# A change to a kernel

A Trainium2 kernel in Tile. Each change is traced through the code before it is run; then its result is given, and at the end why.

## The inputs

From the reference program:

~~~python
kernel_name = 'mk_conv_attn_hybrid_d2_conv_nhwc96_b0d37e'
~~~

The reference program's inputs, by name, type and shape:

~~~text
x: float32 [4, 64, 64, 96]
L0_conv_ln_gamma: float32 [96]
L0_conv_ln_beta: float32 [96]
L0_conv_W_in: float32 [96, 4896]
L0_conv_b_in: float32 [4896]
L0_conv_W_out: float32 [96, 96]
L0_conv_b_out: float32 [96]
L1_attn_Wqkv: float32 [96, 288]
L1_attn_bqkv: float32 [288]
L1_attn_Wff: float32 [96, 96]
L1_attn_bff: float32 [96]
L1_ffn_W1: float32 [384, 96]
L1_ffn_b1: float32 [384]
L1_ffn_W2: float32 [96, 384]
L1_ffn_b2: float32 [96]
~~~

## The kernel

This version passes the check below.

~~~python
from contextlib import ExitStack
import concourse.bass as bass
import concourse.tile as tile
from concourse import mybir
from concourse.masks import make_identity
from concourse._compat import with_exitstack
F32 = mybir.dt.float32
F32R = mybir.dt.float32r
F16 = mybir.dt.float16
F8 = mybir.dt.float8e5
AF = mybir.ActivationFunctionType
ALU = mybir.AluOpType
AX = mybir.AxisListType
P = 128
B, H, W, C = 4, 64, 64, 96
L = H * W
S = 16
CA = C + 1
J = 4
TC = P * J
NCH = L // TC
N = B * NCH
NCG = C // 32
NSH = S // 4
NT = NCG * NSH
G = 32
GR = C // G
HEADS = 6
D = C // HEADS
HID = 4 * C
NK = HID // P
A0, B0, C0 = 3 * C, 3 * C + C * S, 3 * C + 2 * C * S
FRONT = -22
GN0, GN_EVERY = 22, 6
FFN0 = 15
XBUFS = 2 * NCH + 5
DRAIN_EVERY = 2
@with_exitstack
def conv_attn_hybrid_kernel(
    ctx: ExitStack,
    tc: tile.TileContext,
    x: bass.AP,
    ln_gamma: bass.AP,
    ln_beta: bass.AP,
    w_in: bass.AP,
    b_in: bass.AP,
    w_out: bass.AP,
    b_out: bass.AP,
    wqkv: bass.AP,
    bqkv: bass.AP,
    wff: bass.AP,
    bff: bass.AP,
    w1: bass.AP,
    b1: bass.AP,
    w2: bass.AP,
    b2: bass.AP,
    out: bass.AP,
):
    nc = tc.nc
    PSUM = bass.MemoryType.PSUM
    ctx.enter_context(tc.manual_schedule())
    const = ctx.enter_context(tc.tile_pool(name="const", bufs=1))
    big = ctx.enter_context(tc.tile_pool(name="big", bufs=2))
    work = ctx.enter_context(tc.tile_pool(name="work", bufs=2))
    small = ctx.enter_context(tc.tile_pool(name="small", bufs=4))
    psum = ctx.enter_context(tc.tile_pool(name="psum", bufs=1, space=PSUM))
    BANKS = {"A": 2, "B": 1, "C": 1, "Y": 1, "M": 2, "G": 1}
    def bank(tag, shape, name):
        return psum.tile(shape, F32, tag=tag, name=name, bufs=BANKS[tag])
    x_v = x.rearrange("b h w c -> b (h w c)").rearrange(
        "b (i j p c) -> b i p j c", i=NCH, p=P, j=J
    )
    out_v = out.rearrange("b h w c -> b (h w c)").rearrange(
        "b (i j p c) -> b i p j c", i=NCH, p=P, j=J
    )
    xt = {}
    def load_x(b, i):
        t = big.tile([P, J, C], F32, tag="x", name=f"x_{b}_{i}", bufs=XBUFS)
        nc.sync.dma_start(t, x_v[b, i])
        xt[b, i] = t
    for i in range(NCH):
        load_x(0, i)
    gam = const.tile([C, 1], F32, name="gam")
    nc.scalar.dma_start(gam, ln_gamma.unsqueeze(1))
    bet = const.tile([C, 1], F32, name="bet")
    nc.scalar.dma_start(bet, ln_beta.unsqueeze(1))
    raw0 = big.tile([C, A0], F32, tag="x", name="raw0", bufs=XBUFS)
    nc.scalar.dma_start(raw0, w_in[:, 0:A0])
    raws, brows = {}, {}
    for k, c0 in enumerate((B0, A0, C0)):
        for cg in range(NCG):
            t = big.tile([C, 32 * S], F32, tag="xat", name=f"raw{k}{cg}", bufs=NCH + 2)
            n0 = c0 + cg * 32 * S
            nc.scalar.dma_start(t, w_in[:, n0 : n0 + 32 * S])
            raws[k, cg] = t
        brows[k] = work.tile([NCG, 32 * S], F32, tag="ch", name=f"brow{k}", bufs=6)
        nc.scalar.dma_start(
            brows[k], b_in[c0 : c0 + C * S].rearrange("(g n) -> g n", g=NCG)
        )
    b_dug = const.tile([C, 3], F32, name="b_dug")
    for k in range(3):
        nc.scalar.dma_start(b_dug[:, k : k + 1], b_in[k * C : (k + 1) * C].unsqueeze(1))
    ident = const.tile([P, P], F32, name="ident")
    make_identity(nc, ident)
    ones = const.tile([P, P], F32, name="ones")
    nc.gpsimd.memset(ones, 1.0)
    def blocks(name, heads, width, value):
        t = const.tile([C, heads, width], F32, name=name)
        nc.gpsimd.memset(t, value)
        nc.gpsimd.affine_select(
            out=t, in_=t, compare_op=ALU.is_ge, fill=0.0, base=0,
            pattern=[[-width, heads], [0, width]], channel_multiplier=1,
        )
        nc.gpsimd.affine_select(
            out=t, in_=t, compare_op=ALU.is_ge, fill=0.0, base=width - 1,
            pattern=[[width, heads], [0, width]], channel_multiplier=-1,
        )
        return t.rearrange("p h d -> p (h d)")
    third = blocks("third", G, GR, 1.0 / GR)
    mhalf = const.tile([P, J], F32, name="mhalf")
    nc.gpsimd.memset(mhalf, -0.5)
    def split_high(dst, src):
        nc.scalar.copy(dst[0:C, 0], src)
    def split_low(dst, src, engine):
        engine.tensor_tensor(dst[0:C, 1], src, dst[0:C, 0].bitcast(F32), ALU.subtract)
    def split_copies(dst):
        v = dst.bitcast(F32)
        nc.sync.dma_start(v[C:P, 0], v[64:C, 0])
        nc.sync.dma_start(v[C:P, 1], v[64:C, 1])
        nc.sync.dma_start(v[0:64, 2], v[0:64, 0])
        nc.sync.dma_start(v[64:P, 2], v[0:64, 1])
    def split_rows(xs, xl, lo):
        nc.sync.dma_start(xl[0:64, :].bitcast(F32), lo[0:64, :].bitcast(F32))
        nc.sync.dma_start(xl[64:P, :].bitcast(F32), lo[0:64, :].bitcast(F32))
        nc.sync.dma_start(xs[C:P, :].bitcast(F32), lo[64:C, :].bitcast(F32))
    def project(ps, wt, split):
        xs, xl = split
        for n, mv in enumerate((xs, xs, xl)):
            nc.tensor.matmul(ps, lhsT=wt[:, n], rhs=mv, start=(n == 0), stop=(n == 2))
    bets = const.tile([P, 2], F32R, name="bets")
    betl = const.tile([P, 2], F32R, name="betl")
    betlo = const.tile([C, 2], F32R, name="betlo")
    nc.scalar.copy(bets[0:C, :], bet.to_broadcast([C, 2]))
    nc.gpsimd.tensor_tensor(
        betlo, bet.to_broadcast([C, 2]), bets[0:C, :].bitcast(F32), ALU.subtract
    )
    split_rows(bets, betl, betlo)
    w_dug = const.tile([P, 3, 3 * C], F32R, name="w_dug")
    split_high(w_dug, raw0)
    split_low(w_dug, raw0, nc.gpsimd)
    split_copies(w_dug)
    w_bac = [const.tile([P, 3, NCG, NSH * P], F32R, name=f"w_{k}") for k in range(3)]
    b_bac = const.tile([P, 3, NCG, NSH], F32, name="b_bac")
    def cols(k, cg):
        return (
            w_bac[k][:, :, cg].rearrange("k n (s c) -> k n s c", s=S),
            raws[k, cg].rearrange("k (c s) -> k s c", s=S),
        )
    def high(k):
        for cg in range(NCG):
            split_high(*cols(k, cg))
    def low(k, engine):
        for cg in range(NCG):
            split_low(*cols(k, cg), engine)
        split_copies(w_bac[k].rearrange("k n g c -> k n (g c)"))
    def bias_dug():
        ps = bank("Y", [C, 3, 2], "dug_ps")
        for k in range(3):
            project(ps[:, k], w_dug[:, :, k * C : (k + 1) * C], (bets, betl))
        nc.vector.tensor_tensor(b_dug, b_dug, ps[:, :, 0], ALU.add)
    betd = []
    for nm, t in (("s", bets), ("l", betl)):
        m = const.tile([P, NCG, 4], F32R, name=f"betd_{nm}")
        nc.gpsimd.memset(m.bitcast(F32), 0.0)
        for cg in range(NCG):
            nc.gpsimd.tensor_copy(m[:, cg, cg : cg + 1], t[:, 0:1].bitcast(F32))
        betd.append(m)
    def bias(k):
        ps = bank("Y", [4, NSH * P], f"bias_ps{k}")
        for cg in range(NCG):
            for n, t in enumerate((betd[0], betd[0], betd[1])):
                nc.tensor.matmul(
                    ps, lhsT=t[:, cg, :], rhs=w_bac[k][:, n, cg],
                    start=(cg == 0 and n == 0), stop=(cg == NCG - 1 and n == 2),
                )
        row = work.tile([NCG, NSH * P], F32, tag="ch", name=f"bias{k}", bufs=6)
        nc.vector.tensor_tensor(
            row.rearrange("g (s c) -> g s c", s=S),
            ps[0:NCG].rearrange("g (s c) -> g s c", s=S),
            brows[k].rearrange("g (c s) -> g s c", s=S), ALU.add,
        )
        t_ps = bank("C", [P, NSH, NCG], f"biast_ps{k}")
        for sh in range(NSH):
            nc.tensor.transpose(
                t_ps[:, sh, :], row[:, sh * P : (sh + 1) * P], ident[:NCG, :NCG]
            )
        nc.vector.tensor_copy(b_bac[:, k], t_ps.rearrange("p h g -> p g h"))
    w_o = const.tile([CA, C], F32, name="w_o")
    nc.scalar.dma_start(w_o[0:C, :], w_out)
    nc.scalar.dma_start(w_o[C:CA, :], b_out.unsqueeze(0))
    w_qkv = const.tile([CA, 3 * C], F32, name="w_qkv")
    nc.scalar.dma_start(w_qkv[0:C, :], wqkv)
    nc.scalar.dma_start(w_qkv[C:CA, :], bqkv.unsqueeze(0))
    w_ff = const.tile([C, C], F32, name="w_ff")
    nc.scalar.dma_start(w_ff, wff)
    w_qt = const.tile([CA, CA], F32, name="w_qt")
    kvff = const.tile([CA, C], F32, name="kvff")
    nc.scalar.dma_start(kvff[C:CA, :], bff.unsqueeze(0))
    w1_q = const.tile([C, HID], F8, name="w1_q")
    w2_q = const.tile([P, NK, C], F8, name="w2_q")
    b1_q = const.tile([P, NK], F32, name="b1_q")
    b2_q = const.tile([P, C], F32, name="b2_q")
    w1_sb = big.tile([P, NK, C], F32, tag="x", name="w1_sb", bufs=XBUFS)
    nc.scalar.dma_start(w1_sb, w1.rearrange("(m p) k -> p m k", p=P))
    w2_sb = big.tile([C, HID], F32, tag="x", name="w2_sb", bufs=XBUFS)
    nc.scalar.dma_start(w2_sb, w2)
    b1_sb = big.tile([NK, P], F32, tag="x", name="b1_sb", bufs=XBUFS)
    nc.scalar.dma_start(b1_sb, b1.rearrange("(m p) -> m p", p=P))
    b2_sb = big.tile([P, C], F32, tag="x", name="b2_sb", bufs=XBUFS)
    nc.scalar.dma_start(b2_sb, b2.partition_broadcast(P))
    def weights_attention():
        nc.gpsimd.memset(w_qt[C:CA, :], 0.0)
        nc.gpsimd.memset(w_qt[C:CA, C:CA], 1.0)
        ps = bank("Y", [C, CA], "wq_ps")
        nc.tensor.transpose(ps, w_qkv[:, 0:C], ident[:CA, :CA])
        nc.vector.tensor_copy(w_qt[0:C, :], ps)
    def weights_ffn1():
        ps = bank("Y", [C, HID], "w1_ps")
        for m in range(NK):
            nc.tensor.transpose(ps[:, m * P : (m + 1) * P], w1_sb[:, m, :], ident)
        nc.vector.tensor_copy(w1_q, ps, saturate=False)
    def weights_ffn2():
        ps = bank("Y", [P, NK, C], "w2_ps")
        for m in range(NK):
            nc.tensor.transpose(ps[:, m, :], w2_sb[:, m * P : (m + 1) * P], ident[:C, :C])
        nc.vector.tensor_copy(w2_q, ps, saturate=False)
    def weights_bias():
        ps = bank("Y", [P, NK], "b1_ps")
        nc.tensor.transpose(ps, b1_sb, ident[:NK, :NK])
        b1_8 = small.tile([P, NK], F8, tag="b1_8", name="b1_8", bufs=1)
        nc.vector.tensor_copy(b1_8, ps, saturate=False)
        nc.vector.tensor_copy(b1_q, b1_8)
        b2_8 = small.tile([P, C], F8, tag="b2_8", name="b2_8", bufs=1)
        nc.vector.tensor_copy(b2_8, b2_sb, saturate=False)
        nc.vector.tensor_copy(b2_q, b2_8)
    yg = const.tile([CA, TC], F32, name="yg")
    nc.gpsimd.memset(yg[C:CA, :], 1.0)
    xa_t = []
    for r in range(2):
        t = const.tile([P, J, CA], F32, tag=f"xa{r}", name=f"xa{r}")
        nc.gpsimd.memset(t[:, :, C:CA], 1.0)
        xa_t.append(t)
    fold = const.tile([P, 32], F32, name="fold")
    hmask = []
    def late_constants():
        nc.gpsimd.tensor_tensor(fold, ident[:, 0:32], ident[:, 32:64], ALU.add)
        nc.gpsimd.tensor_tensor(fold, fold, ident[:, 64:96], ALU.add)
        nc.gpsimd.tensor_tensor(fold, fold, ident[:, 96:128], ALU.add)
        hmask.append(blocks("hmask", HEADS, D, D ** -0.5))
    gram_ps = bank("G", [CA, CA], "gram")
    nc.vector.memset(gram_ps, 0.0)
    def rsqrt(dst, var, eps):
        nc.gpsimd.tensor_scalar(dst, var, eps, None, ALU.add)
        nc.gpsimd.tensor_tensor(dst, dst, mhalf[:, : dst.shape[1]], ALU.pow)
    class LayerNorm:
        def __init__(self, eps, nm):
            self.eps, self.nm = eps, nm
        def stats(self, src):
            st = small.tile([P, J, 6], F32, tag="st", name=f"st_{self.nm}")
            self.mv = small.tile([P, J, 2], F32, tag="mv", name=f"mv_{self.nm}")
            for j in range(J):
                nc.vector.bn_stats(st[:, j, :], src[:, j, :])
            for j in range(J):
                nc.vector.bn_aggr(self.mv[:, j, :], st[:, j, :])
        def rstd(self):
            self.r = small.tile([P, J], F32, tag="rstd", name=f"rstd_{self.nm}")
            rsqrt(self.r, self.mv[:, :, 1], self.eps)
        def apply(self, dst, src):
            nmr = small.tile([P, J], F32, tag="nmr", name=f"nmr_{self.nm}")
            nc.vector.scalar_tensor_tensor(
                nmr, self.mv[:, :, 0], -1.0, self.r, ALU.mult, ALU.mult
            )
            for j in range(J):
                nc.scalar.activation(
                    dst[:, j, 0:C], src[:, j, :], AF.Identity,
                    bias=nmr[:, j : j + 1], scale=self.r[:, j : j + 1],
                )
        def apply_vector(self, dst, src):
            for j in range(J):
                nc.vector.tensor_scalar(
                    dst[:, j, 0:C], src[:, j, :], self.mv[:, j, 0:1], self.r[:, j : j + 1],
                    ALU.subtract, ALU.mult,
                )
    gn = {}
    def flat(t):
        return t.rearrange("p j c -> p (j c)")
    steps = {}
    def at(step, fn, *args):
        steps.setdefault(step, []).append((fn, args))
    class GroupNorm:
        def __init__(self, b):
            self.b = b
            self.mv = small.tile([C, 2], F32, tag="gmv", name=f"gmv_{b}", bufs=2)
        def transpose(self, n, tag):
            self.ps = bank(tag, [C, TC], f"gx_ps_{self.b}_{n}")
            for j in range(J):
                nc.tensor.transpose(
                    self.ps[:, j * P : (j + 1) * P], xt[self.b, n][:, j, :], ident
                )
        def stats(self, n):
            if n == 0:
                self.st = small.tile([C, NCH, 6], F32, tag="gst", name="gst_0", bufs=1)
            nc.vector.bn_stats(self.st[:, n, :], self.ps)
        def aggregate(self):
            nc.vector.bn_aggr(self.mv, self.st)
        def first(self):
            self.transpose(0, "B")
            t = small.tile([C, 1], F32, tag="gc", name=f"gc_{self.b}", bufs=2)
            nc.scalar.activation(self.ps, self.ps, AF.Copy, accum_out=t)
            self.c = small.tile([C, 1], F32, tag="gmc", name=f"gmc_{self.b}", bufs=2)
            nc.scalar.activation(self.c, t, AF.Copy, scale=-1.0 / TC)
            self.s = small.tile([C, 2, NCH], F32, tag="gsq", name=f"gsq_{self.b}", bufs=2)
        def sums(self, n):
            self.transpose(n, "B")
            for k, fn in enumerate((AF.Identity, AF.Square)):
                nc.scalar.activation(
                    self.ps, self.ps, fn, bias=self.c if k == 0 else 0.0,
                    accum_out=self.s[:, k, n : n + 1],
                )
        def moments(self):
            t = small.tile([C, 2], F32, tag="gt", name=f"gt_{self.b}", bufs=2)
            nc.vector.tensor_reduce(t, self.s, AX.X, ALU.add)
            nc.vector.tensor_scalar_mul(t, t, 1.0 / L)
            nc.vector.tensor_tensor(self.mv[:, 0:1], t[:, 0:1], self.c, ALU.subtract)
            nc.vector.tensor_tensor(t[:, 0:1], t[:, 0:1], t[:, 0:1], ALU.mult)
            nc.vector.tensor_tensor(self.mv[:, 1:2], t[:, 1:2], t[:, 0:1], ALU.subtract)
        def mean(self):
            ps = bank("M", [C, 2], f"gm_ps_{self.b}")
            nc.tensor.matmul(ps[:, 0:1], lhsT=third, rhs=self.mv[:, 0:1], start=True, stop=True)
            self.m = small.tile([C, 2], F32, tag="gm", name=f"gm_{self.b}", bufs=2)
            nc.vector.tensor_copy(self.m[:, 0:1], ps[:, 0:1])
            w = small.tile([C, 1], F32, tag="gw", name=f"gw_{self.b}", bufs=2)
            nc.vector.tensor_tensor(w, self.mv[:, 0:1], self.m[:, 0:1], ALU.subtract)
            nc.vector.scalar_tensor_tensor(
                w, w, w, self.mv[:, 1:2], ALU.mult, ALU.add
            )
            self.w = w
        def root(self):
            ps = bank("M", [C, 2], f"gv_ps_{self.b}")
            nc.tensor.matmul(ps[:, 0:1], lhsT=third, rhs=self.w, start=True, stop=True)
            v = small.tile([C, 1], F32, tag="gv", name=f"gv_{self.b}", bufs=2)
            nc.vector.tensor_scalar(v, ps[:, 0:1], 1e-5, None, ALU.add)
            nc.gpsimd.tensor_tensor(self.m[:, 1:2], v, mhalf[0:C, 0:1], ALU.pow)
        def diagonal(self):
            self.dg = small.tile([C, 2, C], F32, tag="gdg", name=f"gdg_{self.b}", bufs=1)
            for k in range(2):
                nc.scalar.activation(
                    self.dg[:, k, :], ident[0:C, 0:C], AF.Copy, scale=self.m[:, k : k + 1]
                )
        def spread(self):
            ps = bank("M", [P, 2, C], f"gmr_ps_{self.b}")
            nc.tensor.matmul(
                ps.rearrange("p k c -> p (k c)"), lhsT=ones[0:C, :],
                rhs=self.dg.rearrange("p k c -> p (k c)"), start=True, stop=True,
            )
            t = small.tile([P, 2, C], F32, tag="gmr", name=f"gmr_{self.b}", bufs=2)
            nc.scalar.copy(t, ps)
            gn[self.b] = [t[:, k, :].unsqueeze(1).to_broadcast([P, J, C]) for k in range(2)]
    def gn_first():
        q = GroupNorm(0)
        for n in range(NCH):
            q.transpose(n, "AM"[n % 2])
            q.stats(n)
        q.aggregate()
        q.mean()
        q.root()
        q.diagonal()
        q.spread()
    def group_norm(b, s0):
        q = {}
        def make():
            q["g"] = GroupNorm(b)
            q["g"].first()
        def call(name, *args):
            getattr(q["g"], name)(*args)
        at(s0 + GN0 - 6, make)
        for n in range(NCH):
            at(s0 + GN0 + GN_EVERY * n - 8, load_x, b, n)
            at(s0 + GN0 + GN_EVERY * n, call, "sums", n)
        e = s0 + GN0 + GN_EVERY * (NCH - 1) + 1
        for n, name in enumerate(("moments", "mean", "root", "diagonal", "spread")):
            at(e + n, call, name)
    split, rep, gate = {}, {}, {}
    def front(b, i, s0):
        nm = f"{b}_{i}"
        v, ln = {}, LayerNorm(1e-3, f"c_{nm}")
        def centre():
            v["t"] = big.tile([P, J, C], F32, tag="z", name=f"z_{nm}")
            nc.gpsimd.tensor_tensor(v["t"], xt[b, i], gn[b][0], ALU.subtract)
        def scale():
            nc.gpsimd.tensor_tensor(v["t"], v["t"], gn[b][1], ALU.mult)
        def transpose():
            v["ps"] = bank("M", [C, TC], f"xnt_ps_{nm}")
            for j in range(J):
                nc.tensor.transpose(v["ps"][:, j * P : (j + 1) * P], v["t"][:, j, :], ident)
        def high():
            v["xs"] = work.tile([P, TC], F32R, tag="xs", name=f"xs_{nm}")
            nc.scalar.activation(v["xs"][0:C, :], v["ps"], AF.Copy, scale=gam)
        def low():
            lo = work.tile([C, TC], F32R, tag="lo", name=f"lo_{nm}", bufs=1)
            v["xl"] = work.tile([P, TC], F32R, tag="xl", name=f"xl_{nm}")
            nc.vector.scalar_tensor_tensor(
                lo, v["ps"], gam, v["xs"][0:C, :].bitcast(F32), ALU.mult, ALU.subtract
            )
            split_rows(v["xs"], v["xl"], lo)
            split[b, i] = v["xs"], v["xl"]
        def copies(tag, src):
            for cg in range(NCG):
                t = work.tile([P, TC], F32, tag=tag, name=f"{tag}_{nm}_{cg}", bufs=5)
                for q in range(4):
                    nc.sync.dma_start(t[q * 32 : (q + 1) * 32, :], src[cg * 32 : (cg + 1) * 32, :])
                rep[tag, b, i, cg] = t
        def proj(k):
            ps = v["ps"] = bank("M", [C, TC], f"dug{k}_ps_{nm}")
            project(ps, w_dug[:, :, k * C : (k + 1) * C], split[b, i])
        def d_out():
            v["d"] = work.tile([C, TC], F32, tag="d", name=f"d_{nm}", bufs=1)
            nc.scalar.activation(v["d"], v["ps"], AF.Identity, bias=b_dug[:, 2:3])
            copies("d4", v["d"])
        def du_out():
            du = work.tile([C, TC], F32, tag="du", name=f"du_{nm}", bufs=1)
            nc.vector.scalar_tensor_tensor(
                du, v["ps"], b_dug[:, 0:1], v["d"], ALU.add, ALU.mult
            )
            copies("du4", du)
        def gate_out():
            gate[b, i] = work.tile([C, TC], F32, tag="gate", name=f"gate_{nm}")
            nc.scalar.activation(gate[b, i], v["ps"], AF.Sigmoid, bias=b_dug[:, 1:2])
        s = s0 + FRONT
        at(s, centre)
        at(s + 1, scale)
        at(s + 5, lambda: ln.stats(v["t"]))
        at(s + 6, ln.rstd)
        at(s + 7, lambda: ln.apply(v["t"], v["t"]))
        at(s + 10, transpose)
        at(s + 11, high)
        at(s + 11, low)
        at(s + 14, proj, 2)
        at(s + 15, d_out)
        at(s + 15, proj, 0)
        at(s + 16, du_out)
        at(s + 16, proj, 1)
        at(s + 17, gate_out)
    state = {}
    class Tile:
        def __init__(self, k):
            self.g, r = divmod(k, NT)
            self.sh, self.cg = divmod(r, NCG)
            self.b, self.i = divmod(self.g, NCH)
            self.nm = f"{self.b}_{self.i}_{self.sh}_{self.cg}"
            self.cols = slice(self.sh * P, (self.sh + 1) * P)
        def proj(self, tag, wt):
            ps = bank(tag, [P, TC], f"{tag}ps_{self.nm}")
            project(ps, wt[:, :, self.cg, self.cols], split[self.b, self.i])
            return ps
        def bias(self, k):
            return b_bac[:, k, self.cg, self.sh : self.sh + 1]
        def b_proj(self):
            self.b_ps = self.proj("B", w_bac[0])
        def b_copy(self):
            self.bu = work.tile([P, TC], F32, tag="bu", name=f"bu_{self.nm}", bufs=4)
            nc.scalar.activation(self.bu, self.b_ps, AF.Identity, bias=self.bias(0))
        def b_mul(self):
            nc.gpsimd.tensor_tensor(
                self.bu, self.bu, rep["du4", self.b, self.i, self.cg], ALU.mult
            )
        def a_proj(self):
            self.a_ps = self.proj("A", w_bac[1])
        def a_mul(self):
            nc.vector.scalar_tensor_tensor(
                self.a_ps, self.a_ps, self.bias(1), rep["d4", self.b, self.i, self.cg],
                ALU.add, ALU.mult,
            )
        def scan(self):
            self.h = work.tile([P, TC], F32, tag="h", name=f"h_{self.nm}", bufs=3)
            nc.vector.tensor_tensor_scan(
                self.h, self.a_ps, self.bu,
                0.0 if self.i == 0 else state[self.sh, self.cg], ALU.mult, ALU.add,
            )
        def keep(self):
            if self.i < NCH - 1:
                st = small.tile(
                    [P, 1], F32, tag=f"state{self.sh}{self.cg}", name=f"state_{self.nm}", bufs=2
                )
                nc.scalar.copy(st, self.h[:, TC - 1 : TC])
                state[self.sh, self.cg] = st
        def c_proj(self):
            self.c_ps = self.proj("C", w_bac[2])
        def c_mul(self):
            self.ch = work.tile([P, TC], F32, tag="ch", name=f"ch_{self.nm}", bufs=6)
            nc.vector.scalar_tensor_tensor(
                self.ch, self.c_ps, self.bias(2), self.h, ALU.add, ALU.mult
            )
    tiles = {}
    y_ps = {}
    def state_sum(b, i, sh):
        g = b * NCH + i
        if sh == 0:
            y_ps[g] = bank("Y", [C, TC], f"y_ps_{b}_{i}")
        for cg in range(NCG):
            nc.tensor.matmul(
                y_ps[g][cg * 32 : (cg + 1) * 32, :], lhsT=fold,
                rhs=tiles.pop(g * NT + NCG * sh + cg).ch,
                start=(sh == 0), stop=(sh == NSH - 1),
                tile_position=(0, 32 * cg), skip_group_check=True,
            )
    xat = {}
    def tail(b, i, s0):
        nm = f"{b}_{i}"
        v, ln = {}, LayerNorm(1e-5, f"a_{nm}")
        t, xa = xt[b, i], xa_t[i % 2]
        def gated():
            nc.vector.tensor_tensor(
                yg[0:C, :], y_ps.pop(b * NCH + i), gate.pop((b, i)), ALU.mult
            )
        def project_out():
            ps = v["ps"] = bank("M", [P, J, C], f"o_ps_{nm}")
            for j in range(J):
                nc.tensor.matmul(
                    ps[:, j, :], lhsT=yg[:, j * P : (j + 1) * P], rhs=w_o, start=True, stop=True
                )
        def residual():
            nc.vector.tensor_tensor(t, v["ps"], t, ALU.add)
        def gram():
            ps = v["ps"] = bank("M", [CA, J, P], f"xat_ps_{nm}")
            for j in range(J):
                nc.tensor.transpose(ps[:, j, :], xa[:, j, :], ident)
            for j in range(J):
                nc.tensor.matmul(
                    gram_ps, lhsT=xa[:, j, :], rhs=xa[:, j, :], start=False,
                    stop=(i == NCH - 1 and j == J - 1), skip_group_check=True,
                )
        def keep():
            xat[b, i] = big.tile([CA, J, P], F32, tag="xat", name=f"xat_{nm}", bufs=NCH + 2)
            nc.scalar.copy(xat[b, i], v["ps"])
        at(s0 + 1, gated)
        at(s0 + 2, project_out)
        at(s0 + 3, residual)
        at(s0 + 4, lambda: ln.stats(t))
        at(s0 + 5, ln.rstd)
        at(s0 + 6, lambda: ln.apply(xa, t))
        at(s0 + 7, gram)
        at(s0 + 8, keep)
    rmat = {}
    def attn_matrix(b, s0):
        v = {}
        def gram_out():
            v["g"] = work.tile([CA, CA], F32, tag="g_sb", name=f"g_sb_{b}", bufs=1)
            nc.vector.tensor_copy(v["g"], gram_ps)
            nc.vector.memset(gram_ps, 0.0)
        def mm(shape, nm, lhsT, rhs):
            v["ps"] = bank("M", shape, f"{nm}_ps_{b}")
            nc.tensor.matmul(v["ps"], lhsT=lhsT, rhs=rhs, start=True, stop=True)
        def gk():
            mm([CA, C], "gk", v["g"], w_qkv[:, C : 2 * C])
            v["gk"] = work.tile([CA, C], F32, tag="gk", name=f"gk_{b}", bufs=1)
            nc.vector.tensor_copy(v["gk"], v["ps"])
        def kv():
            mm([C, C], "kv", w_qkv[:, 2 * C : 3 * C], v["gk"])
            v["kv"] = work.tile([C, C], F32, tag="kv", name=f"kv_{b}", bufs=1)
            nc.vector.tensor_tensor(
                v["kv"], v["ps"], hmask[0], ALU.mult
            )
        def ff():
            mm([C, C], "f", v["kv"], w_ff)
            nc.vector.tensor_copy(kvff[0:C, :], v["ps"])
        def r():
            mm([CA, C], "r", w_qt, kvff)
            rmat[b] = work.tile([CA, C], F32, tag="rmat", name=f"rmat_{b}")
            nc.vector.tensor_copy(rmat[b], v["ps"])
        for n, fn in enumerate((gram_out, gk, kv, ff, r)):
            at(s0 + 8 + n, fn)
    def ffn(b, i, s0, drain):
        nm = f"{b}_{i}"
        v, ln = {}, LayerNorm(1e-5, f"f_{nm}")
        t = xt[b, i]
        def attention():
            ps = v["ps"] = bank("A" if drain else "M", [P, J, C], f"a_ps_{nm}")
            xa = xat.pop((b, i))
            for j in range(J):
                nc.tensor.matmul(
                    ps[:, j, :], lhsT=xa[:, j, :], rhs=rmat[b], start=True, stop=True
                )
        def residual():
            nc.vector.tensor_tensor(t, v["ps"], t, ALU.add)
        def apply():
            v["xn"] = work.tile([P, J, C], F32, tag="xn2", name=f"xn2_{nm}", bufs=1)
            (ln.apply_vector if drain else ln.apply)(v["xn"], t)
        def transpose():
            ps = bank("B" if drain else "M", [C, TC], f"xq_ps_{nm}")
            for j in range(J):
                nc.tensor.transpose(ps[:, j * P : (j + 1) * P], v["xn"][:, j, :], ident)
            v["xq"] = work.tile([C, TC], F8, tag="xq", name=f"xq_{nm}")
            nc.scalar.activation(v["xq"], ps, AF.Copy, saturate=False)
        def hidden(m):
            v["h", m] = bank(("C", "Y", "M")[m] if drain else "M", [P, TC], f"h_ps{m}_{nm}")
            nc.tensor.matmul(
                v["h", m], lhsT=w1_q[:, m * P : (m + 1) * P], rhs=v["xq"], start=True, stop=True
            )
        def relu(m):
            if m == 0:
                v["hq"] = work.tile([P, NK, TC], F8, tag="hq", name=f"hq_{nm}", bufs=1)
            h16 = work.tile([P, TC], F16, tag="h16", name=f"h16_{m}_{nm}")
            nc.scalar.copy(h16, v["h", m])
            hr = work.tile([P, TC], F16, tag="hr", name=f"hr_{m}_{nm}")
            bias = b1_q[:, m : m + 1]
            if drain:
                nc.vector.tensor_scalar(hr, h16, bias, 0.0, ALU.add, ALU.max)
            else:
                nc.scalar.activation(hr, h16, AF.Relu, bias=bias)
            v["hr", m] = hr
        def quant(m):
            nc.scalar.activation(v["hq"][:, m, :], v["hr", m], AF.Copy, saturate=False)
        def project_out():
            ps = v["ps"] = bank("M", [P, J, C], f"y2_ps_{nm}")
            for j in range(J):
                for m in range(NK):
                    nc.tensor.matmul(
                        ps[:, j, :], lhsT=v["hq"][:, m, j * P : (j + 1) * P], rhs=w2_q[:, m, :],
                        start=(m == 0), stop=(m == NK - 1),
                    )
        def round_out():
            v["y16"] = work.tile([P, J, C], F16, tag="y16", name=f"y16_{nm}", bufs=1)
            nc.scalar.copy(v["y16"], v["ps"])
        def bias_out():
            v["yb"] = work.tile([P, J, C], F16, tag="yb", name=f"yb_{nm}", bufs=1)
            nc.gpsimd.tensor_tensor(
                v["yb"], v["y16"], b2_q.unsqueeze(1).to_broadcast([P, J, C]), ALU.add
            )
        def store():
            o = work.tile([P, J, C], F32, tag="o", name=f"o_{nm}", bufs=1)
            nc.gpsimd.tensor_tensor(o, t, v["yb"], ALU.add)
            nc.sync.dma_start(out_v[b, i], o)
        at(s0, attention)
        at(s0 + 1, residual)
        at(s0 + 2, lambda: ln.stats(t))
        at(s0 + 3, ln.rstd)
        at(s0 + 4, apply)
        at(s0 + 5, transpose)
        for m in range(NK):
            at(s0 + 6 + m, hidden, m)
            at(s0 + 7 + m, relu, m)
            at(s0 + 7 + m + drain, quant, m)
        at(s0 + 10 + drain, project_out)
        at(s0 + 11 + drain, round_out)
        at(s0 + 12 + drain, bias_out)
        at(s0 + 13 + drain, store)
    high(0)
    low(0, nc.gpsimd)
    gn_first()
    high(1)
    low(1, nc.vector)
    high(2)
    at(FRONT, bias_dug)
    at(FRONT + 5, bias, 0)
    at(FRONT + 6, low, 2, nc.vector)
    at(FRONT + 10, bias, 1)
    at(FRONT + 14, bias, 2)
    at(FRONT + 10, late_constants)
    for n, fn in enumerate((weights_attention, weights_ffn1, weights_ffn2, weights_bias)):
        at(FRONT + 15 + n, fn)
    K = N * NT
    for b in range(B):
        for i in range(NCH):
            s0 = (b * NCH + i) * NT
            front(b, i, s0)
            for sh in range(NSH):
                at(s0 + NCG * (sh + 1), state_sum, b, i, sh)
            at(s0 + NT, tail, b, i, s0 + NT)
            if b < B - 1:
                at(s0 + NCH * NT + FFN0, ffn, b, i, s0 + NCH * NT + FFN0, False)
            else:
                e = K + FFN0 + DRAIN_EVERY * i
                at(e, ffn, b, i, e, True)
        if b + 1 < B:
            group_norm(b + 1, b * NCH * NT)
        at((b + 1) * NCH * NT, attn_matrix, b, (b + 1) * NCH * NT)
    def call(step):
        todo = steps.get(step, [])
        n = 0
        while n < len(todo):
            fn, args = todo[n]
            fn(*args)
            n += 1
    s = FRONT
    while s < K or any(q >= s for q in steps):
        for k in (s, s + 1, s + 2):
            if 0 <= k < K and k not in tiles:
                tiles[k] = Tile(k)
        if 0 <= s + 1 < K:
            tiles[s + 1].a_proj()
        if 0 <= s < K:
            tiles[s].c_proj()
        if 0 < s <= K:
            last.keep()
        if 0 <= s + 1 < K:
            tiles[s + 1].b_mul()
        if 0 <= s < K:
            last = tiles[s]
            last.scan()
        if 0 <= s + 1 < K:
            tiles[s + 1].a_mul()
        if 0 <= s < K:
            last.c_mul()
        call(s)
        if 0 <= s + 2 < K:
            tiles[s + 2].b_proj()
            tiles[s + 2].b_copy()
        s += 1
_INS = [
    "x", "L0_conv_ln_gamma", "L0_conv_ln_beta", "L0_conv_W_in", "L0_conv_b_in", "L0_conv_W_out",
    "L0_conv_b_out", "L1_attn_Wqkv", "L1_attn_bqkv", "L1_attn_Wff", "L1_attn_bff", "L1_ffn_W1",
    "L1_ffn_b1", "L1_ffn_W2", "L1_ffn_b2",
]
_OUTS = [((B, H, W, C), "float32")]
def kernel(**inputs):
    import numpy as _np
    import concourse.bacc as _bacc
    import concourse.tile as _tile
    from concourse import mybir as _mybir
    from concourse.bass_utils import run_bass_kernel_spmd as _run
    nc = _bacc.Bacc("TRN2", target_bir_lowering=False, num_devices=1)
    arrays, args = {}, []
    for name in _INS:
        a = _np.ascontiguousarray(inputs[name])
        arrays[f"in_{name}_dram"] = a
        args.append(nc.dram_tensor(f"in_{name}_dram", a.shape, _mybir.dt.from_np(a.dtype), kind="ExternalInput").ap())
    for i, (shape, dtype) in enumerate(_OUTS):
        dt = _mybir.dt.from_np(_np.dtype(dtype))
        args.append(nc.dram_tensor(f"out_{i}_dram", shape, dt, kind="ExternalOutput").ap())
    with _tile.TileContext(nc) as tc:
        conv_attn_hybrid_kernel(tc, *args)
    r = _run(nc, [arrays], core_ids=[0])
    got = tuple(r.results[0][f"out_{i}_dram"] for i in range(len(_OUTS)))
    return got[0]
~~~

## The check

Each version is built for the chip and then run in the instruction-level simulator with its race detector on. The run must end, and the outputs must be finite and agree with the reference within bounds. A version can fail by a data race, a semaphore race, a deadlock, NaN or inf, wrong values, a read of memory that it has not written, or a refusal by the build. The simulator fills memory that was never written with NaN and refuses most reads of bytes that still belong to an earlier tile. Tile gives a tile its slot at its first write; tiles of one tag take their slots in the order in which the code first writes them, while other ready work may be reordered; a deadlock over slots is found when the kernel is built.

## Change 1, to the kernel above

~~~diff
--- before.py
+++ after.py
@@ -31,9 +31,9 @@
 NK = HID // P
 A0, B0, C0 = 3 * C, 3 * C + C * S, 3 * C + 2 * C * S
 FRONT = -22
-GN0, GN_EVERY = 22, 6
-FFN0 = 15
-XBUFS = 2 * NCH + 5
+GN0, GN_EVERY = 24, 6
+FFN0 = 26
+XBUFS = 2 * NCH + 6
 DRAIN_EVERY = 2
 @with_exitstack
 def conv_attn_hybrid_kernel(
@@ -84,7 +84,7 @@
     nc.scalar.dma_start(gam, ln_gamma.unsqueeze(1))
     bet = const.tile([C, 1], F32, name="bet")
     nc.scalar.dma_start(bet, ln_beta.unsqueeze(1))
-    raw0 = big.tile([C, A0], F32, tag="x", name="raw0", bufs=XBUFS)
+    raw0 = big.tile([C, A0], F32, tag="xat", name="raw0", bufs=NCH + 2)
     nc.scalar.dma_start(raw0, w_in[:, 0:A0])
     raws, brows = {}, {}
     for k, c0 in enumerate((B0, A0, C0)):
@@ -93,7 +93,7 @@
             n0 = c0 + cg * 32 * S
             nc.scalar.dma_start(t, w_in[:, n0 : n0 + 32 * S])
             raws[k, cg] = t
-        brows[k] = work.tile([NCG, 32 * S], F32, tag="ch", name=f"brow{k}", bufs=6)
+        brows[k] = work.tile([NCG, 32 * S], F32, tag="ch", name=f"brow{k}", bufs=8)
         nc.scalar.dma_start(
             brows[k], b_in[c0 : c0 + C * S].rearrange("(g n) -> g n", g=NCG)
         )
@@ -183,7 +183,7 @@
                     ps, lhsT=t[:, cg, :], rhs=w_bac[k][:, n, cg],
                     start=(cg == 0 and n == 0), stop=(cg == NCG - 1 and n == 2),
                 )
-        row = work.tile([NCG, NSH * P], F32, tag="ch", name=f"bias{k}", bufs=6)
+        row = work.tile([NCG, NSH * P], F32, tag="ch", name=f"bias{k}", bufs=8)
         nc.vector.tensor_tensor(
             row.rearrange("g (s c) -> g s c", s=S),
             ps[0:NCG].rearrange("g (s c) -> g s c", s=S),
@@ -210,13 +210,13 @@
     w2_q = const.tile([P, NK, C], F8, name="w2_q")
     b1_q = const.tile([P, NK], F32, name="b1_q")
     b2_q = const.tile([P, C], F32, name="b2_q")
-    w1_sb = big.tile([P, NK, C], F32, tag="x", name="w1_sb", bufs=XBUFS)
+    w1_sb = work.tile([P, NK, C], F32, tag="ch", name="w1_sb", bufs=8)
     nc.scalar.dma_start(w1_sb, w1.rearrange("(m p) k -> p m k", p=P))
-    w2_sb = big.tile([C, HID], F32, tag="x", name="w2_sb", bufs=XBUFS)
+    w2_sb = work.tile([C, HID], F32, tag="ch", name="w2_sb", bufs=8)
     nc.scalar.dma_start(w2_sb, w2)
-    b1_sb = big.tile([NK, P], F32, tag="x", name="b1_sb", bufs=XBUFS)
+    b1_sb = work.tile([NK, P], F32, tag="h", name="b1_sb", bufs=2)
     nc.scalar.dma_start(b1_sb, b1.rearrange("(m p) -> m p", p=P))
-    b2_sb = big.tile([P, C], F32, tag="x", name="b2_sb", bufs=XBUFS)
+    b2_sb = work.tile([P, C], F32, tag="h", name="b2_sb", bufs=2)
     nc.scalar.dma_start(b2_sb, b2.partition_broadcast(P))
     def weights_attention():
         nc.gpsimd.memset(w_qt[C:CA, :], 0.0)
@@ -352,7 +352,7 @@
             nc.vector.tensor_scalar(v, ps[:, 0:1], 1e-5, None, ALU.add)
             nc.gpsimd.tensor_tensor(self.m[:, 1:2], v, mhalf[0:C, 0:1], ALU.pow)
         def diagonal(self):
-            self.dg = small.tile([C, 2, C], F32, tag="gdg", name=f"gdg_{self.b}", bufs=1)
+            self.dg = work.tile([C, 2, C], F32, tag="o", name=f"gdg_{self.b}", bufs=1)
             for k in range(2):
                 nc.scalar.activation(
                     self.dg[:, k, :], ident[0:C, 0:C], AF.Copy, scale=self.m[:, k : k + 1]
@@ -383,9 +383,9 @@
             q["g"].first()
         def call(name, *args):
             getattr(q["g"], name)(*args)
-        at(s0 + GN0 - 6, make)
+        at(s0 + GN0 - 1, make)
         for n in range(NCH):
-            at(s0 + GN0 + GN_EVERY * n - 8, load_x, b, n)
+            at(s0 + GN0 + GN_EVERY * n - 3, load_x, b, n)
             at(s0 + GN0 + GN_EVERY * n, call, "sums", n)
         e = s0 + GN0 + GN_EVERY * (NCH - 1) + 1
         for n, name in enumerate(("moments", "mean", "root", "diagonal", "spread")):
@@ -468,7 +468,7 @@
         def b_proj(self):
             self.b_ps = self.proj("B", w_bac[0])
         def b_copy(self):
-            self.bu = work.tile([P, TC], F32, tag="bu", name=f"bu_{self.nm}", bufs=4)
+            self.bu = work.tile([P, TC], F32, tag="bu", name=f"bu_{self.nm}", bufs=5)
             nc.scalar.activation(self.bu, self.b_ps, AF.Identity, bias=self.bias(0))
         def b_mul(self):
             nc.gpsimd.tensor_tensor(
@@ -482,7 +482,7 @@
                 ALU.add, ALU.mult,
             )
         def scan(self):
-            self.h = work.tile([P, TC], F32, tag="h", name=f"h_{self.nm}", bufs=3)
+            self.h = work.tile([P, TC], F32, tag="h", name=f"h_{self.nm}", bufs=2)
             nc.vector.tensor_tensor_scan(
                 self.h, self.a_ps, self.bu,
                 0.0 if self.i == 0 else state[self.sh, self.cg], ALU.mult, ALU.add,
@@ -497,12 +497,16 @@
         def c_proj(self):
             self.c_ps = self.proj("C", w_bac[2])
         def c_mul(self):
-            self.ch = work.tile([P, TC], F32, tag="ch", name=f"ch_{self.nm}", bufs=6)
+            self.ch = work.tile([P, TC], F32, tag="ch", name=f"ch_{self.nm}", bufs=8)
             nc.vector.scalar_tensor_tensor(
                 self.ch, self.c_ps, self.bias(2), self.h, ALU.add, ALU.mult
             )
     tiles = {}
     y_ps = {}
+    def pair_sum(k):
+        t = tiles.pop(k).ch
+        s = tiles[k - NCG].ch
+        nc.gpsimd.tensor_tensor(s, s, t, ALU.add)
     def state_sum(b, i, sh):
         g = b * NCH + i
         if sh == 0:
@@ -511,7 +515,7 @@
             nc.tensor.matmul(
                 y_ps[g][cg * 32 : (cg + 1) * 32, :], lhsT=fold,
                 rhs=tiles.pop(g * NT + NCG * sh + cg).ch,
-                start=(sh == 0), stop=(sh == NSH - 1),
+                start=(sh == 0), stop=(sh == NSH - 2),
                 tile_position=(0, 32 * cg), skip_group_check=True,
             )
     xat = {}
@@ -549,8 +553,8 @@
         at(s0 + 4, lambda: ln.stats(t))
         at(s0 + 5, ln.rstd)
         at(s0 + 6, lambda: ln.apply(xa, t))
-        at(s0 + 7, gram)
-        at(s0 + 8, keep)
+        at(s0 + 8, gram)
+        at(s0 + 9, keep)
     rmat = {}
     def attn_matrix(b, s0):
         v = {}
@@ -579,7 +583,7 @@
             rmat[b] = work.tile([CA, C], F32, tag="rmat", name=f"rmat_{b}")
             nc.vector.tensor_copy(rmat[b], v["ps"])
         for n, fn in enumerate((gram_out, gk, kv, ff, r)):
-            at(s0 + 8 + n, fn)
+            at(s0 + 10 + n, fn)
     def ffn(b, i, s0, drain):
         nm = f"{b}_{i}"
         v, ln = {}, LayerNorm(1e-5, f"f_{nm}")
@@ -597,22 +601,24 @@
             v["xn"] = work.tile([P, J, C], F32, tag="xn2", name=f"xn2_{nm}", bufs=1)
             (ln.apply_vector if drain else ln.apply)(v["xn"], t)
         def transpose():
-            ps = bank("B" if drain else "M", [C, TC], f"xq_ps_{nm}")
+            ps = bank("C" if drain else "M", [C, TC], f"xq_ps_{nm}")
             for j in range(J):
                 nc.tensor.transpose(ps[:, j * P : (j + 1) * P], v["xn"][:, j, :], ident)
-            v["xq"] = work.tile([C, TC], F8, tag="xq", name=f"xq_{nm}")
+            tag, bufs = ("bu", 5) if drain else ("xq", 1)
+            v["xq"] = work.tile([C, TC], F8, tag=tag, name=f"xq_{nm}", bufs=bufs)
             nc.scalar.activation(v["xq"], ps, AF.Copy, saturate=False)
         def hidden(m):
-            v["h", m] = bank(("C", "Y", "M")[m] if drain else "M", [P, TC], f"h_ps{m}_{nm}")
+            v["h", m] = bank("BYC"[m] if drain else "M", [P, TC], f"h_ps{m}_{nm}")
             nc.tensor.matmul(
                 v["h", m], lhsT=w1_q[:, m * P : (m + 1) * P], rhs=v["xq"], start=True, stop=True
             )
         def relu(m):
             if m == 0:
-                v["hq"] = work.tile([P, NK, TC], F8, tag="hq", name=f"hq_{nm}", bufs=1)
-            h16 = work.tile([P, TC], F16, tag="h16", name=f"h16_{m}_{nm}")
+                tag, bufs = ("ch", 8) if drain else ("hq", 1)
+                v["hq"] = work.tile([P, NK, TC], F8, tag=tag, name=f"hq_{nm}", bufs=bufs)
+            h16 = work.tile([P, TC], F16, tag="h16", name=f"h16_{m}_{nm}", bufs=1)
             nc.scalar.copy(h16, v["h", m])
-            hr = work.tile([P, TC], F16, tag="hr", name=f"hr_{m}_{nm}")
+            hr = work.tile([P, TC], F16, tag="hr", name=f"hr_{m}_{nm}", bufs=1)
             bias = b1_q[:, m : m + 1]
             if drain:
                 nc.vector.tensor_scalar(hr, h16, bias, 0.0, ALU.add, ALU.max)
@@ -622,7 +628,7 @@
         def quant(m):
             nc.scalar.activation(v["hq"][:, m, :], v["hr", m], AF.Copy, saturate=False)
         def project_out():
-            ps = v["ps"] = bank("M", [P, J, C], f"y2_ps_{nm}")
+            ps = v["ps"] = bank("A" if drain else "M", [P, J, C], f"y2_ps_{nm}")
             for j in range(J):
                 for m in range(NK):
                     nc.tensor.matmul(
@@ -630,15 +636,20 @@
                         start=(m == 0), stop=(m == NK - 1),
                     )
         def round_out():
-            v["y16"] = work.tile([P, J, C], F16, tag="y16", name=f"y16_{nm}", bufs=1)
+            tag, bufs = ("d4", 5) if drain else ("y16", 1)
+            v["y16"] = work.tile([P, J, C], F16, tag=tag, name=f"y16_{nm}", bufs=bufs)
             nc.scalar.copy(v["y16"], v["ps"])
         def bias_out():
-            v["yb"] = work.tile([P, J, C], F16, tag="yb", name=f"yb_{nm}", bufs=1)
+            tag, bufs = ("du4", 5) if drain else ("yb", 1)
+            v["yb"] = work.tile([P, J, C], F16, tag=tag, name=f"yb_{nm}", bufs=bufs)
             nc.gpsimd.tensor_tensor(
                 v["yb"], v["y16"], b2_q.unsqueeze(1).to_broadcast([P, J, C]), ALU.add
             )
         def store():
-            o = work.tile([P, J, C], F32, tag="o", name=f"o_{nm}", bufs=1)
+            if drain:
+                o = big.tile([P, J, C], F32, tag="z", name=f"o_{nm}")
+            else:
+                o = work.tile([P, J, C], F32, tag="o", name=f"o_{nm}", bufs=1)
             nc.gpsimd.tensor_tensor(o, t, v["yb"], ALU.add)
             nc.sync.dma_start(out_v[b, i], o)
         at(s0, attention)
@@ -646,15 +657,15 @@
         at(s0 + 2, lambda: ln.stats(t))
         at(s0 + 3, ln.rstd)
         at(s0 + 4, apply)
-        at(s0 + 5, transpose)
-        for m in range(NK):
-            at(s0 + 6 + m, hidden, m)
-            at(s0 + 7 + m, relu, m)
-            at(s0 + 7 + m + drain, quant, m)
-        at(s0 + 10 + drain, project_out)
-        at(s0 + 11 + drain, round_out)
-        at(s0 + 12 + drain, bias_out)
-        at(s0 + 13 + drain, store)
+        at(s0 + 6, transpose)
+        for m, d in enumerate((8, 9, 11)):
+            at(s0 + d, hidden, m)
+            at(s0 + d + 1, relu, m)
+            at(s0 + d + 1, quant, m)
+        at(s0 + (14 if drain else 17), project_out)
+        at(s0 + (15 if drain else 18), round_out)
+        at(s0 + (16 if drain else 19), bias_out)
+        at(s0 + (17 if drain else 20), store)
     high(0)
     low(0, nc.gpsimd)
     gn_first()
@@ -674,13 +685,15 @@
         for i in range(NCH):
             s0 = (b * NCH + i) * NT
             front(b, i, s0)
-            for sh in range(NSH):
-                at(s0 + NCG * (sh + 1), state_sum, b, i, sh)
-            at(s0 + NT, tail, b, i, s0 + NT)
+            for sh in range(0, NSH, 2):
+                for cg in range(NCG):
+                    at(s0 + NCG * (sh + 1) + cg + 1, pair_sum, s0 + NCG * (sh + 1) + cg)
+                at(s0 + NCG * (sh + 2) + 1, state_sum, b, i, sh)
+            at(s0 + NT, tail, b, i, s0 + NT + 1)
             if b < B - 1:
                 at(s0 + NCH * NT + FFN0, ffn, b, i, s0 + NCH * NT + FFN0, False)
             else:
-                e = K + FFN0 + DRAIN_EVERY * i
+                e = K + 16 + DRAIN_EVERY * i
                 at(e, ffn, b, i, e, True)
         if b + 1 < B:
             group_norm(b + 1, b * NCH * NT)
@@ -693,9 +706,11 @@
             fn(*args)
             n += 1
     s = FRONT
+    made = set()
     while s < K or any(q >= s for q in steps):
-        for k in (s, s + 1, s + 2):
-            if 0 <= k < K and k not in tiles:
+        for k in (s, s + 1, s + 2, s + 3):
+            if 0 <= k < K and k not in made:
+                made.add(k)
                 tiles[k] = Tile(k)
         if 0 <= s + 1 < K:
             tiles[s + 1].a_proj()
@@ -703,8 +718,8 @@
             tiles[s].c_proj()
         if 0 < s <= K:
             last.keep()
-        if 0 <= s + 1 < K:
-            tiles[s + 1].b_mul()
+        if 0 <= s + 2 < K:
+            tiles[s + 2].b_mul()
         if 0 <= s < K:
             last = tiles[s]
             last.scan()
@@ -713,9 +728,9 @@
         if 0 <= s < K:
             last.c_mul()
         call(s)
-        if 0 <= s + 2 < K:
-            tiles[s + 2].b_proj()
-            tiles[s + 2].b_copy()
+        if 0 <= s + 3 < K:
+            tiles[s + 3].b_proj()
+            tiles[s + 3].b_copy()
         s += 1
 _INS = [
     "x", "L0_conv_ln_gamma", "L0_conv_ln_beta", "L0_conv_W_in", "L0_conv_b_in", "L0_conv_W_out",
~~~

### Trace

1. Hunks, in order.
 - Constants: GN0 24, FFN0 26, XBUFS 22.
 - raw0 moves to tag "xat" (10 slots).
 - brow and bias rows share "ch" with bufs 8. w1_sb and w2_sb move to "ch", b1_sb and b2_sb to "h" (bufs 2).
 - dg moves to work tag "o", bufs 1.
 - GroupNorm: make at GN0-1, loads at -3.
 - bu gets 5 slots, h gets 2, ch gets 8.
 - New `pair_sum` on gpsimd. state_sum runs only for sh 0 and 2.
 - gram, keep and attn_matrix run later.
 - FFN: new drain banks, drain tags "bu", "ch", "d4", "du4", "z"; single xq, h16, hr; new steps.
 - Main loop: b_proj three ahead, b_mul two ahead, and a `made` set.

2. Startup slots, with NCH=8, NT=12, K=384. "xat" takes raw0 plus nine raws, exactly 10. "ch" takes brow0-2, w1_sb, w2_sb and three bias rows, exactly 8. The readers include `weights_ffn2` at step -5 and `bias` 2 at -8, and all come before the first c_mul at step 0. "h" takes b1_sb and b2_sb, read in `weights_bias` at step -4, before the first scan at 0. No startup tile outlives the need for its slot.

3. Space. The growth is small, but the total must be formed.
 - const: 55296 for w_bac, 3456 w_dug, 3136 xa, 2048 yg and the rest, about 70176.
 - big: 22*1536 + 10*2048 + 2*1536 = 57344.
 - work: ch 16384, d4 and du4 20480, bu 10240, xs and xl 8192, gate 4096, h 4096, lo, d and du 6144, and the others 10656, giving 80288.
 - small: about 3968.
 - Total 211776, against about 208 KiB. It fits with about 1.2 KiB to spare. The Trainium skill's SBUF page gives the limit as "≈208 KiB", so a little doubt stays.

4. x slots. Batch 2, n=6 is allocation 22 and needs x(0,0). Its store is at 122+20=142; the load is at 96+21+36=153. Batch 2, n=7: store 154, load 159. Batch 3, n=6 needs x(1,0): store 238, load 249. Batch 3, n=7: 250 against 255. Each release precedes its load. Within GroupNorm the load at 21+6n precedes `first` at 23 and sums at 24+6n; spread at 71 precedes the next batch's centre at 74.

5. Is the pair sum complete and ordered? `pair_sum` for k=3 runs at step 4, after c_mul(3) at step 3, and adds into tile 0. k=5 runs at step 6; state_sum sh=0 at step 7 pops tiles 0, 1, 2. Tiles 6-8 take 9-11 at steps 10-12, and state_sum sh=2 runs at 13 with stop at NSH-2=2. The fold matrix is the same for every sh, so the sum is algebraically unchanged. The last group's pair runs at K, its state_sum at K+1, gated at K+2. Popped tiles are not recreated: each is popped after its own step, and the loop makes only tiles s to s + 3. At most five ch are live, of 8.

6. Lookahead. At s=-3 tile 0 is made and b_proj/b_copy run; b_mul(0) is at s=-2, scan(0) at 0. du4 for group 0 is written at -6, before. For a middle group, xs is made at 12g-11, b_proj(12g) runs at 12g-3, and the last c_proj at 12g+11; xs of g+2 comes at 12g+13. bu holds three live of 5. h with 2 slots: scan(s) reuses h(s-2), whose keep came at s-1.

7. du4 has 5 slots, and at step 12g-6 the three old copies are still live (b_mul of 12g-3..12g-1 comes at 12g-5..12g-3). The third new copy waits on the sync queue for b_mul(12g-3), which needs only b_copy from 12g-6 and old du4. No cycle arises. d4's third copy waits for a_mul(12g-3) at 12g-4; the vector work before it needs no later sync DMA.

8. Tag "o" with one slot: diagonal falls at 96b+70, spread at 96b+71. Does an FFN store meet them? With b=1, diagonal is at 166; store of ffn(0,2) is at 24+142=166 too. The diagonal was registered first, so o is first written after dg but before spread in code order. The gpsimd add must wait for the spread matmul. Can spread depend on that add? It reads dg (ACT), whose scale column came from gpsimd at 165. Ahead of it on TensorE stand hidden(0), b_proj(169), a_proj(168), c_proj(167); their banks are freed by ACT and scan(166)/c_mul(166), whose b_mul ran at 164. Its M slot is freed by earlier vector and ACT reads. Nothing leads back to the stalled add, so it is a stall across engines, not a cycle. It relies on other ready work proceeding, as step 7's wait also does.

9. PSUM "M" (2 slots) by step mod 12: transpose 0-1, proj 4-7, o_ps 3-4, gram 9-10, attention 2-3, xq 8, hidden 10-11, 11-0, 1-2, y2 7-8. Of these, never more than two at once. In step 11 relu(0) is listed before hidden(1); GroupNorm's and attn_matrix's tiles are freed in their own step. gram of i=7 is at 96(b+1)+9, gram_out at +10, rmat at +14, attention at +26. xat lives 100 steps, under 120.

10. Drain. e=400+2i; rmat(3) comes at 398. A holds attention and y2, two slots. C holds xq_ps (e+6) and hidden 2 (e+11, read at e+12); relu of i-3 is listed before the transpose of i. B and Y each last a step, and y_ps was freed at K+2. xn2: the transpose of i at e+6 is listed before apply of i+1. h16 and hr alternate ACT, vector, ACT, with quant beside its relu, so single buffers only serialise. hq is 1536 bytes in a 2048 slot; the other borrowed tags fit too. ffn(2,7) from step 398 overlaps, but uses M and is listed first on shared tags. hq, non-drain: 9 to 17, period 12; xq 6 to 11.

11. No fault has been found. The riskiest access is o against dg in the single "o" slot at steps 166 and 262; it is closed by spread's operands, `lhsT=ones[0:C, :]` and `rhs=self.dg...`, neither of which waits on the stalled add. Next is the space margin. The forecast is a pass, with a slot deadlock as the leading alternative.

Verdict before the run: it passes the check (chance of passing: 85 in 100).

### Result

The version passed the check. It also gave the right result on a Trainium2 chip.

## Why change 1 passed

A near version deadlocked:

~~~text
DeadlockException: Deadlock detected!
Tile yb_2_7_15529 (needed by I-15530, InstTensorTensor from kernel.py::643) is waiting for a slot of tag 'yb' of pool 'work' (bufs=1); all of that tag's slots are held by yb_3_0_15480.
Tile y16_3_1_15534 (needed by I-15535, InstTensorCopy from kernel.py::640) is waiting for a slot of tag 'y16' of pool 'work' (bufs=1); all of that tag's slots are held by y16_2_7_15478.
Tile h_ps0_3_5_15577 (needed by I-15578, InstMatmult from kernel.py::612) is waiting for a slot of tag 'B' of pool 'psum' (bufs=1); all of that tag's slots are held by h_ps0_3_4_15505.
[cut]
~~~

From that version to this one:

~~~diff
--- before.py
+++ after.py
@@ -637,13 +637,18 @@
                     )
         def round_out():
-            v["y16"] = work.tile([P, J, C], F16, tag="y16", name=f"y16_{nm}", bufs=1)
+            tag, bufs = ("d4", 5) if drain else ("y16", 1)
+            v["y16"] = work.tile([P, J, C], F16, tag=tag, name=f"y16_{nm}", bufs=bufs)
             nc.scalar.copy(v["y16"], v["ps"])
         def bias_out():
-            v["yb"] = work.tile([P, J, C], F16, tag="yb", name=f"yb_{nm}", bufs=1)
+            tag, bufs = ("du4", 5) if drain else ("yb", 1)
+            v["yb"] = work.tile([P, J, C], F16, tag=tag, name=f"yb_{nm}", bufs=bufs)
             nc.gpsimd.tensor_tensor(
                 v["yb"], v["y16"], b2_q.unsqueeze(1).to_broadcast([P, J, C]), ALU.add
             )
         def store():
-            o = work.tile([P, J, C], F32, tag="o", name=f"o_{nm}", bufs=1)
+            if drain:
+                o = big.tile([P, J, C], F32, tag="z", name=f"o_{nm}")
+            else:
+                o = work.tile([P, J, C], F32, tag="o", name=f"o_{nm}", bufs=1)
             nc.gpsimd.tensor_tensor(o, t, v["yb"], ALU.add)
             nc.sync.dma_start(out_v[b, i], o)
~~~

The fragile place is where the last ordinary block, `ffn(2,7)`, meets the first drain block. Calls start at steps 398 and 400. Ordinary `bias_out` and `store` come at +19 and +20, drain ones at +16 and +17. So `yb_3_0` is written at step 416, `yb_2_7` at 417, and the `store` that frees `yb_3_0` is also at 417. At 417 `ffn(2,7)` is registered first, so its gpsimd `bias_out` stands ahead of `store` for (3,0), also on gpsimd.

With one shared "yb" slot, that add waits for a release behind it on its own engine. The message says so: `yb_2_7` waits on the slot "held by yb_3_0". `y16_3_1` waiting on `y16_2_7` follows, since the stuck add is its reader; the "B" wait is likely downstream.

`tag, bufs = ("du4", 5) if drain else ("yb", 1)` removes that wait. The d4 and z choices separate the neighbouring tiles; whether each is needed alone was not run. The borrowed tags are idle by then: the last `b_mul` is at 381, the last `a_mul` at 382, the last `z` begins at 350.

The earlier passing kernel also shared "yb", but there (2,7) stored at 400 and (3,0) reached `bias_out` at 412. The rule comes from code order under `tc.manual_schedule()` and the message.

The trace in hindsight. Step 10 decided it, but thinly: it saw "ffn(2,7) from step 398 overlaps" and closed the borrowed tags by size ("the other borrowed tags fit too"). It never set `bias_out` at 417 against `store` at 417, so the protection was not named. Being listed first is what locks a shared "yb". Step 11's choice, `o` against `dg`, recounts correctly at 166 and 262, yet the near version broke elsewhere. The sum of 211776 bytes recounts, and the pass settles the space doubt of step 3 and the stalls of steps 7 and 8.

To carry over. When a schedule change makes blocks with different stage offsets overlap, list each single-slot tag's writes and releasing reads in code order. Check that no write waits on a release queued later on the same engine.
